# A change to a kernel

A Trainium2 kernel in Tile. Each change is traced through the code before it is run; then its result is given, and at the end why.

## The inputs

From the reference program:

~~~python
kernel_name = 'mk_cond_seq_d2_seqx_r4_4bc551'
~~~

The reference program's inputs, by name, type and shape:

~~~text
x: float32 [2, 1024, 288]
cond_1152: float32 [2, 288]
L0_cond_W_qkv: float32 [288, 864]
L0_cond_b_qkv: float32 [864]
L0_cond_W_proj: float32 [288, 288]
L0_cond_b_proj: float32 [288]
L0_cond_W_fc1: float32 [288, 1152]
L0_cond_b_fc1: float32 [1152]
L0_cond_W_fc2: float32 [1152, 288]
L0_cond_b_fc2: float32 [288]
L0_cond_W_ada: float32 [288, 1728]
L0_cond_b_ada: float32 [1728]
L1_cond_qkv_w: float32 [288, 864]
L1_cond_qkv_b: float32 [864]
L1_cond_proj_w: float32 [288, 288]
L1_cond_proj_b: float32 [288]
L1_cond_fc1_w: float32 [288, 1152]
L1_cond_fc1_b: float32 [1152]
L1_cond_fc2_w: float32 [1152, 288]
L1_cond_fc2_b: float32 [288]
L1_cond_ada_w: float32 [288, 1728]
L1_cond_ada_b: float32 [1728]
~~~

## The kernel

This version passes the check below. Parts that the changes do not touch are left out, as marked.

~~~python
from contextlib import ExitStack
import concourse.bass as bass
import concourse.tile as tile
from concourse import mybir
from concourse.masks import make_identity
from concourse._compat import with_exitstack
F32 = mybir.dt.float32
F32R = mybir.dt.float32r
BF16 = mybir.dt.bfloat16
I32 = mybir.dt.int32
AF = mybir.ActivationFunctionType
ALU = mybir.AluOpType
AX = mybir.AxisListType
B, T, C = 2, 1024, 288
H, D = 16, 18
FF = 1152
NT = T // 128
NF = FF // 128
EPS = 1e-6
SCALE = float(D) ** -0.5
SLOT = 2688
NSLOT = 8
VW = 320
PASSES = [
# ... lines 25 to 35 left out
    def __init__(self, g):
        self.g, self.done, self.value = g, False, None
    def step(self):
        if not self.done:
            try:
                next(self.g)
            except StopIteration as e:
                self.done, self.value = True, e.value
@with_exitstack
def tile_dit2(ctx: ExitStack, tc: tile.TileContext, x, cond, *rest):
# ... lines 46 to 48 left out
    W = [dict(zip(names, rest[10 * l : 10 * l + 10])) for l in range(2)]
    const = ctx.enter_context(tc.tile_pool(name="const", bufs=1))
    slots = ctx.enter_context(tc.tile_pool(name="slots", bufs=NSLOT))
    work = ctx.enter_context(tc.tile_pool(name="work", bufs=2))
    psum = ctx.enter_context(tc.tile_pool(name="psum", bufs=2, space=bass.MemoryType.PSUM))
    dram = ctx.enter_context(tc.tile_pool(name="dram", bufs=1, space=bass.MemoryType.DRAM))
    def slot(shape, dt, name):
        return slots.tile(shape, dt, tag="slot", name=name)
    def ps_s(name):
        return psum.tile([128, 1024], F32, tag="S", name=name)
    def ps_t(name):
        return psum.tile([128, 512], F32, tag="T", name=name)
    def ps_m(name):
        return psum.tile([128, 512], F32, tag="M", name=name)
    def stg(shape, dt, name):
        return work.tile(shape, dt, tag="stg", name=name, bufs=4)
    def t288(name):
        return work.tile([128, C], F32, tag="t288", name=name, bufs=3)
    def dma(out, in_):
        if out.dtype == F32R:
            out = out.bitcast(F32)
        if in_.dtype == F32R:
            in_ = in_.bitcast(F32)
        nc.sync.dma_start(out=out, in_=in_)
    ident = const.tile([128, 128], F32, name="ident")
    make_identity(nc, ident)
    pbuf = const.tile([128, 2, 4, 512], F32, name="pbuf")
    qbuf = const.tile([128, 4, T], F32R, name="qbuf")
    kbuf = const.tile([128, 4, 2, T], F32R, name="kbuf")
# ... lines 78 to 85 left out
    od = [dram.tile([T, C], F32, name=f"od{b}") for b in range(B)]
    xs = [dram.tile([T, C], F32, name=f"xs{b}") for b in range(B)]
    csil = const.tile([97, 3, B], F32, name="csil")
    adad = [dram.tile([B, 6, C], F32, name=f"adad{l}") for l in range(2)]
    def prep_cond():
        c6 = work.tile([6, 96], F32, name="c6")
        dma(out=c6, in_=cond.rearrange("b (k p) -> (b k) p", p=96))
        pc = ps_m("pc")
        nc.tensor.transpose(pc[:96, :6], c6, ident[:6, :6])
        ce = work.tile([96, 6], F32, name="ce")
        nc.scalar.activation(ce, pc[:96, :6], AF.Exp, scale=-1.0)
        cd = work.tile([96, 6], F32, name="cd")
        nc.vector.tensor_scalar(cd, ce, 1.0, None, ALU.add)
        cr = work.tile([96, 6], F32, name="cr")
        nc.vector.reciprocal(cr, cd)
        nc.vector.memset(csil, 1.0)
        nc.vector.tensor_tensor(
            csil[:96].rearrange("p k b -> p b k"),
            cr.rearrange("p (b k) -> p b k", b=B),
            pc[:96, :6].rearrange("p (b k) -> p b k", b=B),
            ALU.mult,
        )
    def ada_rows(l, c0, n):
        wa = slot([97, 3, n * C], F32, f"wa{l}{c0}")
        cols = slice(c0 * C, (c0 + n) * C)
        dma(out=wa[:96], in_=W[l]["W_ada"][:, cols].rearrange("(k p) n -> p k n", p=96))
        dma(out=wa[96:97, 2, :], in_=W[l]["b_ada"][cols].unsqueeze(0))
        row = slot([B, n, C], F32, f"adarow{l}{c0}")
        for i in range(n):
            comp = c0 + i
            pa = ps_m(f"pa{l}{comp}")
            for k in range(3):
                kr = 97 if k == 2 else 96
                nc.tensor.matmul(
                    pa[:B, :C],
                    csil[:kr, k, :],
                    wa[:kr, k, i * C : (i + 1) * C],
                    start=(k == 0),
                    stop=(k == 2),
                )
            nc.vector.tensor_scalar(
                row[:, i, :], pa[:B, :C], 1.0 if comp % 3 == 1 else 0.0, None, ALU.add
            )
        dma(out=adad[l][:, c0 : c0 + n, :], in_=row)
    def ada_load(l, c0, n, b):
        ad = work.tile([128, n, C], F32, tag=f"ada{c0}", name=f"ada{l}{c0}{b}")
        dma(
            out=ad.rearrange("p c n -> p (c n)"),
            in_=adad[l][b, c0 : c0 + n, :].rearrange("c n -> (c n)").partition_broadcast(128),
        )
        return ad
    def copy(eng, out, in_):
        if eng == "a":
            nc.scalar.copy(out, in_)
        elif eng == "v":
            nc.vector.tensor_copy(out, in_)
        else:
            nc.gpsimd.tensor_copy(out, in_)
    def sub(eng, out, a, b):
        (nc.vector if eng == "v" else nc.gpsimd).tensor_tensor(out, a, b, ALU.subtract)
    def load_stack(w, c0, n, name, eng="gg", raw=None, wt=None):
        if raw is None:
            raw = slot([128, 5, n], F32, name + "r")
        for dst, r0, k, s0 in (
            (0, 0, 128, 0),
            (1, 0, 128, 128),
            (2, 0, 32, 256),
            (2, 32, 96, 0),
            (3, 0, 128, 96),
# ... lines 155 to 165 left out
    def load_fc2(w, name, eng="gg"):
        raw = slot([128, NF, C], F32, name + "r")
        dma(out=raw, in_=w.rearrange("(k p) n -> p k n", p=128))
        wh = slot([128, NF, C], F32R, name + "h")
        wl = slot([128, NF, C], F32R, name + "l")
        copy(eng[0], wh, raw)
        sub(eng[1], wl, raw, wh.bitcast(F32))
        return wh, wl
    def bcast_bias(v, c0, name):
        t = work.tile([128, C], F32, tag="bias", name=name, bufs=2)
        dma(out=t, in_=v[c0 : c0 + C].partition_broadcast(128))
        return t
    def ln_stats(xt, mv, name):
        st = work.tile([128, 6], F32, tag="st", name="st" + name)
        nc.vector.bn_stats(st, xt)
        nc.vector.bn_aggr(mv, st)
    def ln_rstd(mv, n, name):
        v = work.tile([128, n], F32, tag=f"v{n}", name="v" + name)
        nc.vector.tensor_scalar(v, mv[:, :, 1], EPS, None, ALU.add)
        y = work.tile([128, n], F32, tag=f"y{n}", name="y" + name)
        nc.vector.tensor_scalar(y.bitcast(I32), v.bitcast(I32), 1, None, ALU.arith_shift_right)
        nc.vector.tensor_scalar(
            y.bitcast(I32), y.bitcast(I32), -1, 0x5F3759DF, ALU.mult, ALU.add
        )
        nc.vector.tensor_scalar(v, v, -0.5, None, ALU.mult)
        for i in range(3):
            a = work.tile([128, n], F32, tag=f"a{n}", name=f"a{i}" + name)
            nc.vector.tensor_tensor(a, y, y, ALU.mult)
            nc.vector.tensor_tensor(a, a, v, ALU.mult)
            nc.vector.scalar_tensor_tensor(y, a, 1.5, y, ALU.add, ALU.mult)
        return y
    def ln_apply(xt, mean, rs, sc1, sh, name):
        t = t288("lt" + name)
        nc.vector.scalar_tensor_tensor(t, xt, mean, sc1, ALU.subtract, ALU.mult)
        h = t288("lh" + name)
        nc.vector.scalar_tensor_tensor(h, t, rs, sh, ALU.mult, ALU.add)
        return h
    def split(src, name):
        sp = work.tile([128, 640], F32R, tag="sp", name="sp" + name, bufs=4)
        spf = sp.bitcast(F32)
        nc.scalar.copy(sp[:, 0:C], src)
        nc.vector.tensor_tensor(sp[:, C : 2 * C], src, spf[:, 0:C], ALU.subtract)
        nc.gpsimd.tensor_copy(sp[:, 576:640], spf[:, 224:288])
        return spf
    def transpose(spf, dst, name, ev):
        pt = ps_s("pt" + name)
        for i in range(5):
            nc.tensor.transpose(pt[:, 128 * i : 128 * (i + 1)], spf[:, 128 * i : 128 * (i + 1)], ident)
        pv = pt[:, 0:640].rearrange("p (k t) -> p k t", t=128)
        if len(dst.shape) == 4:
            pv = pv.rearrange("p k (i r) -> p k i r", r=16)
        copy(ev, dst, pv)
    def split_transpose(src, dst, name, ev):
        transpose(split(src, name), dst, name, ev)
    def phase_q(l, b, L):
        src = x[b] if l == 0 else xs[b]
        hT = [slot([128, 5, 512], F32R, f"hT{l}{b}{i}") for i in range(2)]
        V = slot([128, NT, VW], F32, f"V{l}{b}")
        nc.gpsimd.memset(V, 1.0)
        L.V[b] = V
        qks = dram.tile([32, 2, D, T], F32R, name=f"qks{l}{b}")
        L.qks[b] = qks
        for i in range(NT):
            nm = f"q{l}{b}{i}"
            if i % 4 == 0:
                mv = work.tile([128, 4, 2], F32, tag="mv4", name=f"mv{l}{b}{i}")
                xq = []
                for j in range(4):
                    xt = work.tile([128, C], F32, tag="xt", name=f"xt{nm}{j}", bufs=4)
                    dma(out=xt, in_=src[(i + j) * 128 : (i + j + 1) * 128, :])
                    ln_stats(xt, mv[:, j, :], f"{nm}{j}")
                    xq.append(xt)
                rs = ln_rstd(mv, 4, nm)
            j = i % 4
            h = ln_apply(
                xq[j], mv[:, j, 0:1], rs[:, j : j + 1], L.msa[b][:, 1, :], L.msa[b][:, 0, :], nm
            )
            split_transpose(h, hT[i // 4][:, :, (i % 4) * 128 : (i % 4) * 128 + 128], nm, "va"[i % 2])
            yield
        for half in range(2):
            for mt in (0, 2, 1, 3, 4):
                m0 = mt * 126
                mm = min(126, 2 * C - m0)
                wt, wo = (L.wqk0, m0) if mt < 3 else (L.wqk1, m0 - 378)
                pq = ps_m(f"pq{l}{b}{half}{mt}")
                for n, (xa, wa, kr) in enumerate(PASSES):
                    nc.tensor.matmul(
                        pq[:mm, :],
                        wt[:kr, wa, wo : wo + mm],
# ... lines 255 to 287 left out
    LEAD = 11
    def phase_a(l, L):
        nblk = B * 8
        pairs = {}
        mx = {}
        acc = {}
        P = {}
        def load_pair(b, p):
            qt, kt = qbuf[:, p % 4], kbuf[:, p % 4]
            qks = L.qks[b]
            h = 2 * p
            dma(out=qt[0:72, :], in_=qks[h : h + 2].rearrange("h a d t -> (h a d) t"))
            dma(out=qt[72:108, :], in_=qks[h : h + 2, 0])
            for e in range(2):
                ks = qks[16 + h + e]
                r, r2 = 36 * e, 72 + 18 * e
                dma(out=kt[r : r + 18, e, :], in_=ks[0])
                dma(out=kt[r + 18 : r + 36, e, :], in_=ks[0])
                dma(out=kt[r2 : r2 + 18, e, :], in_=ks[1])
            pairs[(b, p)] = (qt, kt)
        def blk(n):
            return n // 8, (n % 8) // 2, n % 2
        later = []
        def s_tile(s, e):
            n, i = divmod(s, 8)
            b, g, half = blk(n)
            if i == 0 and e == 0:
                mx[n] = work.tile([128, 16], F32, tag="mx", name=f"mx{l}{n}", bufs=3)
            qt, pp = divmod(i, 2)
            qst, kt = pairs[(b, 2 * g + pp)]
            tl = ps_s(f"S{l}{s}{e}")
            q0 = half * 512 + qt * 128
            for c in range(2):
                nc.tensor.matmul(
                    tl[:, 512 * c : 512 * c + 512],
                    qst[0:108, q0 : q0 + 128],
                    kt[0:108, e, 512 * c : 512 * c + 512],
                    start=True,
                    stop=True,
                )
            col = 4 * (2 * pp + e) + qt
            nc.vector.tensor_reduce(mx[n][:, col : col + 1], tl, AX.X, ALU.max)
            if i == 7 and e == 1:
                later.append(lambda: max_rows(n))
        def max_rows(n):
            b, g, half = blk(n)
            pm = ps_m(f"pm{l}{n}")
            nc.tensor.transpose(pm[:16, :128], mx[n], ident)
            mr = work.tile([16, 128], F32R, tag="mr", name=f"mr{l}{n}")
            nc.vector.tensor_scalar(mr, pm[:16, :128], -1.0, None, ALU.mult)
            for i in range(2):
                dma(
                    out=pairs[(b, 2 * g + i)][0][108:110, half * 512 : half * 512 + 512],
                    in_=mr[8 * i : 8 * i + 8, :],
                )
        def st_pair(s, pp):
            n, kt_i = divmod(s, 8)
            b, g, half = blk(n)
            p = P[s] = pbuf[:, s % 2]
            qst, kt = pairs[(b, 2 * g + pp)]
            for e in range(2):
                tl = ps_t(f"T{l}{s}{pp}{e}")
                nc.tensor.matmul(
                    tl,
                    kt[0:110, e, kt_i * 128 : kt_i * 128 + 128],
                    qst[0:110, half * 512 : half * 512 + 512],
                    start=True,
                    stop=True,
                )
                nc.scalar.activation(p[:, 2 * pp + e, :], tl, AF.Exp, scale=SCALE)
        def av_step(s):
            n, kt_i = divmod(s, 8)
            b, g, half = blk(n)
            if kt_i == 0:
                acc[n] = ps_m(f"av{l}{n}")
            p = P.pop(s)
            for j in range(4):
                h = 4 * g + j
                nc.tensor.matmul(
                    acc[n][32 * j : 32 * j + 32, :],
                    L.V[b][:, kt_i, 19 * h : 19 * h + 32],
                    p[:, j, :],
                    start=(kt_i == 0),
                    stop=(kt_i == 7),
                )
            if kt_i == 7:
                ot = stg([128, 512], F32, f"ot{l}{n}")
                nc.scalar.copy(ot, acc.pop(n))
                later.append(lambda: finish(n, ot))
        def finish(n, ot):
# ... lines 378 to 384 left out
            rd = work.tile([128, 4, 4], F32, tag="rd", name=f"rd{l}{n}")
            nc.vector.reciprocal(rd, pv[:, :, :, D])
            on = work.tile([128, C], F32, tag="ox", name=f"on{l}{n}")
# ... lines 388 to 400 left out
        nsteps = nblk * 8
        for t in range(-LEAD, nsteps + 1):
            s = t + LEAD
            if t == -LEAD:
                for p in range(4):
                    load_pair(0, p)
            elif s % 16 == 12 and s > 16:
                q = 2 * (s // 16) + 2
                if q < 16:
                    for i in range(2):
                        load_pair((q + i) // 8, (q + i) % 8)
            todo, later = later, []
            if 0 <= t < nsteps:
                st_pair(t, 0)
            for f in todo:
                f()
            if s < nsteps:
                s_tile(s, 0)
                s_tile(s, 1)
            if 0 <= t < nsteps:
                st_pair(t, 1)
            if 0 < t:
                av_step(t - 1)
            yield t
        for f in later:
            f()
    def gate_bias(l, b, L):
        g1 = work.tile([128, C], F32, tag="gb1", name=f"gb1{l}{b}", bufs=1)
        nc.gpsimd.tensor_tensor(g1, L.gate[b][:, 0, :], L.bp, ALU.mult)
        g2 = work.tile([128, C], F32, tag="gb2", name=f"gb2{l}{b}", bufs=1)
        nc.gpsimd.tensor_tensor(g2, L.mlp[b][:, 2, :], L.b2, ALU.mult)
        L.gb[b] = (g1, g2)
    def mlp_front(l, b, L, q, rows, osrc):
        if q == 0:
            gate_bias(l, b, L)
        h2 = qflat[:, 1280 * (q % 2) : 1280 * (q % 2) + 1280].rearrange("p (k t) -> p k t", k=5)
        mv = work.tile([128, 2, 2], F32, tag="mv2", name=f"mv2{l}{b}{q}")
        x2, xin, so, sh = [], [], [], []
        nms = [f"p{l}{b}{q}{i}" for i in range(2)]
        for i, nm in enumerate(nms):
            xt = work.tile([128, C], F32, tag="xt", name="xt" + nm, bufs=4)
            dma(out=xt, in_=rows[i])
            nc.gpsimd.tensor_tensor(xt, xt, L.gb[b][0], ALU.add)
            xin.append(xt)
            x2.append(work.tile([128, C], F32, tag="x2", name="x2" + nm, bufs=4))
            so.append(split(osrc(i), "o" + nm))
        yield
        oT = []
        for i, nm in enumerate(nms):
            oT.append(work.tile([128, 5, 128], F32R, tag="oT", name="oT" + nm))
            transpose(so[i], oT[i], "o" + nm, "v")
            yield
        for i, nm in enumerate(nms):
            pp = ps_m("pp" + nm)
            for n, (xa, wa, kr) in enumerate(PASSES):
                nc.tensor.matmul(
                    pp[:, :C], oT[i][:kr, xa, :], L.wp[:kr, wa, :], start=(n == 0), stop=(n == 6)
                )
            t = t288("pt" + nm)
            nc.vector.tensor_tensor(t, pp[:, :C], L.gate[b][:, 0, :], ALU.mult)
            nc.vector.tensor_tensor(x2[i], t, xin[i], ALU.add)
            ln_stats(x2[i], mv[:, i, :], nm)
            if i == 0:
                yield
        rs = ln_rstd(mv, 2, f"p{l}{b}{q}")
        for i, nm in enumerate(nms):
            h = ln_apply(
                x2[i], mv[:, i, 0:1], rs[:, i : i + 1], L.mlp[b][:, 1, :], L.mlp[b][:, 0, :], nm
            )
            sh.append(split(h, "h" + nm))
            nc.gpsimd.tensor_tensor(x2[i], x2[i], L.gb[b][1], ALU.add)
        yield
        for i, nm in enumerate(nms):
            transpose(sh[i], h2[:, :, i * 128 : i * 128 + 128], "h" + nm, "a")
            if i == 0:
                yield
        return h2, x2
    def mlp_back(l, b, L, q, h2, x2, dst):
        gelu = AF.Gelu_apprx_tanh if l == 0 else AF.Gelu
        gh = slot([128, NF, 256], F32R, f"gh{l}{b}{q}")
        gl = slot([128, NF, 256], F32R, f"gl{l}{b}{q}")
        for m in range(NF):
            pf = ps_t(f"pf{l}{b}{q}{m}")
            wt = L.w1[m // 3]
            mo = (m % 3) * 128
            for n, (xa, wa, kr) in enumerate(PASSES):
                nc.tensor.matmul(
                    pf[:, :256],
                    wt[:kr, wa, mo : mo + 128],
                    h2[:kr, xa, :],
                    start=(n == 0),
                    stop=(n == 6),
                )
            g = stg([128, 256], F32, f"g{l}{b}{q}{m}")
            bias = L.b1[:, m : m + 1]
            nc.scalar.activation(g, pf[:, :256], gelu, bias=bias)
            nc.scalar.activation(gh[:, m, :], pf[:, :256], gelu, bias=bias)
            nc.vector.tensor_tensor(gl[:, m, :], g, gh[:, m, :].bitcast(F32), ALU.subtract)
            yield
        pz = ps_s(f"pz{l}{b}{q}")
        terms = [(k, g, w) for k in range(NF) for g, w in ((gh, L.w2h), (gh, L.w2l), (gl, L.w2h))]
        for i in range(2):
            po = pz[:, 512 * i : 512 * i + C]
            for n, (k, g, w) in enumerate(terms):
                nc.tensor.matmul(
                    po, g[:, k, i * 128 : i * 128 + 128], w[:, k, :], start=(n == 0), stop=(n == 26)
                )
                if n % 9 == 8 and n < 26:
                    yield
            t = t288(f"zt{l}{b}{q}{i}")
            nc.vector.tensor_tensor(t, po, L.mlp[b][:, 2, :], ALU.mult)
            y = t288(f"y{l}{b}{q}{i}")
            nc.vector.tensor_tensor(y, t, x2[i], ALU.add)
            dma(out=dst[i], in_=y)
            if i == 0:
                yield
    def rows0(t, b, q):
        return [t[b][(2 * q + i) * 128 : (2 * q + i + 1) * 128, :] for i in range(2)]
    def front0(b, q, L):
        def osrc(i):
            ox = work.tile([128, C], F32, tag="ox", name=f"ox{b}{q}{i}")
            dma(out=ox, in_=rows0(od, b, q)[i])
            return ox
        return mlp_front(0, b, L, q, rows0(x, b, q), osrc)
    QPARTS = (0, 1, 0, 1, 0, 2)
    KPARTS = (0, 0, 1, 1, 2, 0)
    def make_masks():
        mq = slot([8, 16 * 256], BF16, "mq")
        m1 = slot([8, 8, 32], F32, "m1")
        nc.vector.tensor_copy(m1, ident[:8, :8].unsqueeze(2).to_broadcast([8, 8, 32]))
        nc.vector.tensor_copy(
            mq.rearrange("p (h n) -> p h n", h=16),
            m1.rearrange("p i r -> p (i r)").unsqueeze(1).to_broadcast([8, 16, 256]),
        )
        mk = slot([10, 16 * 256], BF16, "mk")
        nc.vector.memset(mk, 1.0)
        nc.vector.tensor_scalar(mk[:8], mq, -1.0, 1e30, ALU.add, ALU.mult)
        md = [dram.tile([n, 16 * 256], BF16, name=f"md{n}") for n in (8, 10)]
        dma(out=md[0], in_=mq)
        dma(out=md[1], in_=mk)
        return md
    def phase_q1(b, qtr, L):
        hT = qflat[:, 2560:3840].rearrange("p (k t) -> p k t", k=5)
        sp = []
        for i in range(2):
            nm = f"r{b}{qtr}{i}"
            xt = work.tile([128, C], F32, tag="xt", name="xt" + nm, bufs=4)
            t0 = qtr * 256 + i * 128
            dma(out=xt, in_=xs[b][t0 : t0 + 128, :])
            mv = work.tile([128, 1, 2], F32, tag="mv1", name="mv" + nm)
            ln_stats(xt, mv[:, 0, :], nm)
            rs = ln_rstd(mv, 1, nm)
            h = ln_apply(xt, mv[:, 0, 0:1], rs, L.msa[b][:, 1, :], L.msa[b][:, 0, :], nm)
            sp.append(split(h, nm))
        yield
        for i in range(2):
            dst = hT.rearrange("p k (i o r) -> p o k i r", i=8, o=2)[:, i]
            transpose(sp[i], dst, f"r{b}{qtr}{i}", "va"[i])
        yield
        qkd = dram.tile([32, 3, D, 256], BF16, name=f"qkd{b}{qtr}")
        vd = L.vd[b]
        L.qkd[b, qtr] = qkd
        for mt in range(7):
            mm = min(126, 3 * C - mt * 126)
            wt, wo = L.wqkv[mt // 2], (mt % 2) * 126
            pq = ps_m(f"pq{b}{qtr}{mt}")
            for n, (xa, wa, kr) in enumerate(PASSES):
                nc.tensor.matmul(
                    pq[:mm, :256],
                    wt[:kr, wa, wo : wo + mm],
                    hT[:kr, xa, :],
                    start=(n == 0),
                    stop=(n == 6),
                )
            nm = f"{b}{qtr}{mt}"
            bq = L.bqkv[:mm, mt : mt + 1]
            full = stg([128, 256], F32, "f" + nm)
            nc.scalar.activation(full[:mm], pq[:mm, :256], AF.Identity, bias=bq)
            u0, nu = mt * 7, mm // D
            nqk = max(0, min(nu, 32 - u0))
            if nqk < nu:
                v0 = nqk * D
                dma(out=vd[u0 + nqk - 32 : u0 + nu - 32, :, 256 * qtr : 256 * qtr + 256], in_=full[v0:mm])
            if nqk:
                mq = nqk * D
                bb = stg([128, 3, 256], BF16, "b" + nm)
                nc.scalar.activation(bb[:mq, 0, :], pq[:mq, :256], AF.Identity, bias=bq[:mq])
                r1 = stg([128, 256], F32, "r1" + nm)
                nc.vector.tensor_tensor(r1[:mq], full[:mq], bb[:mq, 0, :], ALU.subtract)
                nc.scalar.copy(bb[:mq, 1, :], r1[:mq])
                nc.gpsimd.tensor_tensor(bb[:mq, 2, :], r1[:mq], bb[:mq, 1, :], ALU.subtract)
                for k in range(3):
                    dma(out=qkd[u0 : u0 + nqk, k], in_=bb[:mq, k, :])
            yield
    kturn = [0]
    def kview(dt):
        i = kturn[0] % 2
        kturn[0] += 1
        t = kbuf[:, 2 * i : 2 * i + 2].rearrange("p a e t -> p (a e t)")
        return t.bitcast(dt)
    def phase_v1(b, L):
        vt = kview(F32).rearrange("p (h n) -> p h n", h=16)
# ... lines 603 to 609 left out
        L.V = pbuf.rearrange("p o b c -> p o (b c)").rearrange("p o (r c d) -> p o r c d", r=16, c=4)
        for r in range(0, 32, 4):
# ... lines 612 to 617 left out
            else:
                nc.vector.tensor_copy(dst, pv)
            yield
    def phase_a1(b, qtr, L, md):
        qkd = L.qkd[b, qtr]
        nm = f"{b}{qtr}"
        kv = kview(BF16).rearrange("p (w h n) -> p w h n", w=2, h=16)
        st = []
        for w, parts in enumerate((QPARTS, KPARTS)):
            t = kv[:, w]
            for k, part in enumerate(parts):
                dma(
                    out=t[18 * k : 18 * k + 18],
                    in_=qkd[16 * w : 16 * w + 16, part].rearrange("h d n -> d h n"),
                )
            dma(out=t[108 : 116 + 2 * w].rearrange("p h n -> p (h n)"), in_=md[w])
            st.append(t.rearrange("p h (i r) -> p (h i) r", r=32))
        qs, ks = st
        yield
        mrow = []
        for o in range(2):
            on = f"{nm}{o}"
            mx = work.tile([128, 16], F32, tag="mx1", name="mx" + on)
            for half in range(2):
                ps = ps_s(f"s{half}" + on)
                for i in range(8):
                    r = 16 * o + 8 * half + i
                    nc.tensor.matmul(
                        ps[:, 128 * i : 128 * i + 128],
                        qs[0:116, :, r],
                        ks[0:116, :, r],
                        start=True,
                        stop=True,
                    )
                nc.vector.tensor_reduce(
                    mx[:, 8 * half : 8 * half + 8], ps.rearrange("p (g n) -> p g n", n=128), AX.X, ALU.max
                )
                if half:
                    mh = work.tile([128, 2, 16], BF16, tag="mh", name="mh" + on)
                    nc.vector.tensor_scalar(mh[:, 0, :], mx, -1.0, None, ALU.mult)
                    nc.vector.scalar_tensor_tensor(
                        mh[:, 1, :], mx, -1.0, mh[:, 0, :], ALU.mult, ALU.subtract
                    )
                    for k in range(2):
                        dma(out=qs[116 + k : 117 + k, :, 16 * o : 16 * o + 16], in_=mh[:, k, :])
                yield
        av = [None, None]
        P = {}
        res = []
        def av_step(o, m):
            if m == 0:
                av[o] = ps_m(f"av{nm}{o}")
            for j in range(4):
                nc.tensor.matmul(
                    av[o][32 * j : 32 * j + 32, 128 * m : 128 * m + 128],
                    L.V[:, o, 4 * m + j, qtr, :],
                    P[o, m][:, 128 * j : 128 * j + 128],
                    start=True,
                    stop=True,
                )
            if m == 3:
                ot = stg([128, 512], F32, f"ot{nm}{o}")
                nc.scalar.copy(ot, av[o])
                av[o] = ot
        def finish(o):
# ... lines 683 to 689 left out
            rd = work.tile([128, 16], F32, tag="rd1", name="rd" + on)
            nc.vector.reciprocal(rd, pj[:, :, D])
            ox = work.tile([128, C], F32, tag="ox", name="ox" + on)
# ... lines 693 to 721 left out
        return res
    def rows1(t, b, qtr):
        v = t[b].rearrange("(h r) c -> h r c", r=64)
        return [v[:, 8 * g : 8 * g + 8, :] for g in (2 * qtr, 2 * qtr + 1)]
    def load_q_weights(l, L):
        w = W[l]
        L.wqk0 = load_stack(w["W_qkv"], 0, 378, f"wqk0{l}", "av")
        L.wqk1 = load_stack(w["W_qkv"], 378, 198, f"wqk1{l}", "av")
        L.wv = load_stack(w["W_qkv"], 576, 288, f"wv{l}", "ag")
        L.bqk = work.tile([128, 5], F32, tag="bqk", name=f"bqk{l}", bufs=1)
        dma(
            out=L.bqk[:126, 0:4], in_=w["b_qkv"][0:504].rearrange("(m p) -> p m", p=126)
        )
        dma(out=L.bqk[:72, 4:5], in_=w["b_qkv"][504:576].unsqueeze(1))
        L.bv = bcast_bias(w["b_qkv"], 2 * C, "bv")
    def load_q_weights1(L):
        w = W[1]
        L.wqkv = []
        for i in range(4):
            n = min(252, 864 - 252 * i)
            raw = pflat[:, 1280 * (i % 3) : 1280 * (i % 3) + 5 * n].rearrange("p (k n) -> p k n", k=5)
            wt = kbuf[:, i].rearrange("p e t -> p (e t)")[:, : 7 * n].rearrange("p (k n) -> p k n", k=7)
            L.wqkv.append(load_stack(w["W_qkv"], 252 * i, n, f"wqkv{i}", "ag", raw, wt))
        L.bqkv = work.tile([128, 7], F32, tag="bqkv", name="bqkv", bufs=1)
        dma(out=L.bqkv[:126, 0:6], in_=w["b_qkv"][0:756].rearrange("(m p) -> p m", p=126))
        dma(out=L.bqkv[:108, 6:7], in_=w["b_qkv"][756:864].unsqueeze(1))
    def load_p_weights(l, L, eng):
        w = W[l]
        L.wp = load_stack(w["W_proj"], 0, C, f"wp{l}", eng)
        L.bp = bcast_bias(w["b_proj"], 0, "bp")
        yield
        L.w1 = []
        for i in range(3):
            L.w1.append(load_stack(w["W_fc1"], 384 * i, 384, f"w1{l}{i}", eng))
            yield
        L.w2h, L.w2l = load_fc2(w["W_fc2"], f"w2{l}", eng)
        L.b1 = work.tile([128, NF], F32, tag="b1", name=f"b1{l}", bufs=1)
        dma(out=L.b1, in_=w["b_fc1"].rearrange("(m p) -> p m", p=128))
        L.b2 = bcast_bias(w["b_fc2"], 0, "b2")
    def drain(g):
        while True:
            try:
                next(g)
            except StopIteration as e:
                return e.value
    def weave(*gens):
        gens = [(g if isinstance(g, Gen) else Gen(g), n) for g, n in gens]
        while not all(g.done for g, _ in gens):
            for g, n in gens:
                for _ in range(n):
                    g.step()
        return [g.value for g, _ in gens]
    prep_cond()
    L = L0 = Block()
    L.V, L.qks, L.gb = [None] * B, [None] * B, [None] * B
    ada_rows(0, 0, 3)
    load_q_weights(0, L)
    L.msa = [ada_load(0, 0, 2, b) for b in range(B)]
    drain(phase_q(0, 0, L))
    ada_rows(0, 3, 3)
    L.gate = [ada_load(0, 2, 1, b) for b in range(B)]
    L.mlp = [ada_load(0, 3, 3, b) for b in range(B)]
    A = phase_a(0, L)
    PE, ACT = mybir.EngineType.PE, mybir.EngineType.Activation
    order = tc.manual_schedule(engines={PE})
    order.__enter__()
    Q = phase_q(0, 1, L)
# ... lines 789 to 793 left out
    pw = load_p_weights(0, L, "gg")
    P0 = [(b, q) for b in range(B) for q in range(4)]
    fr = Gen(front0(0, 0, L))
    for t in A:
        if t in (66, 74, 82, 98, 106):
            next(pw, None)
        if t == 10:
            ada_rows(1, 0, 3)
            ada_rows(1, 3, 3)
        if t == 12:
            md = make_masks()
        if t >= 120:
            fr.step()
    order.__exit__(None, None, None)
    order = tc.manual_schedule(engines={PE, ACT})
    order.__enter__()
    def run(pattern, **gens):
        for c in pattern.replace(" ", ""):
            if gens[c] is not None:
                gens[c].step()
        for c, g in gens.items():
            while c != "A" and g is not None and not g.done:
                g.step()
    L = L1 = Block()
    L.gb = [None] * B
    L.qkd = {}
    L.vd = [dram.tile([16, D, T], F32, name=f"vd{b}") for b in range(B)]
    load_q_weights1(L1)
    run("", F=fr)
    for i, (b, q) in enumerate(P0):
        bk = Gen(mlp_back(0, b, L0, q, *fr.value, rows0(xs, b, q)))
        fr = Gen(front0(*P0[i + 1], L0)) if i < 7 else None
        if i == 2:
            L1.msa = [ada_load(1, 0, 2, b) for b in range(B)]
        qn = Gen(phase_q1(*P0[i - 2], L1)) if i >= 2 else None
        run("FBBFFQBBFBFBBQBBQ QBFQBQFBQBQBQB", B=bk, F=fr, Q=qn)
    pw = Gen(load_p_weights(1, L, "ag"))
    for i in (6, 7):
        run("QQWQQWQQWQQWQ", Q=Gen(phase_q1(*P0[i], L)), W=pw)
    L.gate = [ada_load(1, 2, 1, b) for b in range(B)]
    L.mlp = [ada_load(1, 3, 3, b) for b in range(B)]
    def attn(i):
        def g():
            b, q = P0[i]
            if q == 0:
                yield from phase_v1(b, L)
            return (yield from phase_a1(b, q, L, md))
        return Gen(g())
    def front1(i, ox):
        b, q = P0[i]
        return Gen(mlp_front(1, b, L, q, rows1(xs, b, q), lambda k: ox[k]))
    an = [attn(i) for i in range(8)]
    run("", X=an[0])
    fr = front1(0, an[0].value)
    run("AAAAAAAA FFF AA F A F AA F A F AAA", A=an[1], F=fr)
    for i, (b, q) in enumerate(P0):
        bk = Gen(mlp_back(1, b, L, q, *fr.value, rows1(out, b, q)))
        pv = an[i + 1] if i < 7 else None
        ac = an[i + 2] if i < 6 else None
        pre = "A" * (9 if i == 2 else 1)
        if pv is not None:
            bk.step()
            run("X", X=pv)
            fr = front1(i + 1, pv.value)
        else:
            fr = None
        run(pre + "BBFB AFF BABF ABF ABB BABA FF BAABAABAABA", A=ac, B=bk, F=fr)
    order.__exit__(None, None, None)
_INS = [
    "x",
# ... lines 864 to 885 left out
_OUTS = [((2, 1024, 288), "float32")]
def kernel(**inputs):
# ... lines 888 to 894 left out
    for name in _INS:
        a = _np.ascontiguousarray(inputs[name])
        arrays[f"in_{name}_dram"] = a
        args.append(nc.dram_tensor(f"in_{name}_dram", a.shape, _mybir.dt.from_np(a.dtype), kind="ExternalInput").ap())
    for i, (shape, dtype) in enumerate(_OUTS):
        dt = _mybir.dt.from_np(_np.dtype(dtype))
        args.append(nc.dram_tensor(f"out_{i}_dram", shape, dt, kind="ExternalOutput").ap())
# ... lines 902 to 907 left out
~~~

## The check

Each version is built for the chip and then run in the instruction-level simulator with its race detector on. The run must end, and the outputs must be finite and agree with the reference within bounds. A version can fail by a data race, a semaphore race, a deadlock, NaN or inf, wrong values, a read of memory that it has not written, or a refusal by the build. The simulator fills memory that was never written with NaN and refuses most reads of bytes that still belong to an earlier tile. Tile gives a tile its slot at its first write; tiles of one tag take their slots in the order in which the code first writes them, while other ready work may be reordered; a deadlock over slots is found when the kernel is built.

## Change 1, to the kernel above

~~~diff
--- before.py
+++ after.py
@@ -55,11 +55,11 @@
     def slot(shape, dt, name):
         return slots.tile(shape, dt, tag="slot", name=name)
     def ps_s(name):
-        return psum.tile([128, 1024], F32, tag="S", name=name)
+        return psum.tile([128, 512], F32, tag="S", name=name, bufs=3)
     def ps_t(name):
-        return psum.tile([128, 512], F32, tag="T", name=name)
+        return psum.tile([128, 512], F32, tag="T", name=name, bufs=3)
     def ps_m(name):
-        return psum.tile([128, 512], F32, tag="M", name=name)
+        return psum.tile([128, 512], F32, tag="M", name=name, bufs=2)
     def stg(shape, dt, name):
         return work.tile(shape, dt, tag="stg", name=name, bufs=4)
     def t288(name):
@@ -110,23 +110,24 @@
         cols = slice(c0 * C, (c0 + n) * C)
         dma(out=wa[:96], in_=W[l]["W_ada"][:, cols].rearrange("(k p) n -> p k n", p=96))
         dma(out=wa[96:97, 2, :], in_=W[l]["b_ada"][cols].unsqueeze(0))
-        row = slot([B, n, C], F32, f"adarow{l}{c0}")
-        for i in range(n):
-            comp = c0 + i
-            pa = ps_m(f"pa{l}{comp}")
-            for k in range(3):
-                kr = 97 if k == 2 else 96
+        pa = ps_m(f"pa{l}{c0}")
+        for k in range(3):
+            kr = 97 if k == 2 else 96
+            for i in range(n):
                 nc.tensor.matmul(
-                    pa[:B, :C],
+                    pa[32 * i : 32 * i + B, :C],
                     csil[:kr, k, :],
                     wa[:kr, k, i * C : (i + 1) * C],
                     start=(k == 0),
                     stop=(k == 2),
                 )
+        for i in range(n):
+            comp = c0 + i
+            row = work.tile([B, C], F32, tag="t288", name=f"adarow{l}{comp}", bufs=3)
             nc.vector.tensor_scalar(
-                row[:, i, :], pa[:B, :C], 1.0 if comp % 3 == 1 else 0.0, None, ALU.add
+                row, pa[32 * i : 32 * i + B, :C], 1.0 if comp % 3 == 1 else 0.0, None, ALU.add
             )
-        dma(out=adad[l][:, c0 : c0 + n, :], in_=row)
+            dma(out=adad[l][:, comp, :], in_=row)
     def ada_load(l, c0, n, b):
         ad = work.tile([128, n, C], F32, tag=f"ada{c0}", name=f"ada{l}{c0}{b}")
         dma(
@@ -207,16 +208,18 @@
         nc.vector.tensor_tensor(sp[:, C : 2 * C], src, spf[:, 0:C], ALU.subtract)
         nc.gpsimd.tensor_copy(sp[:, 576:640], spf[:, 224:288])
         return spf
-    def transpose(spf, dst, name, ev):
-        pt = ps_s("pt" + name)
-        for i in range(5):
-            nc.tensor.transpose(pt[:, 128 * i : 128 * (i + 1)], spf[:, 128 * i : 128 * (i + 1)], ident)
-        pv = pt[:, 0:640].rearrange("p (k t) -> p k t", t=128)
-        if len(dst.shape) == 4:
-            pv = pv.rearrange("p k (i r) -> p k i r", r=16)
-        copy(ev, dst, pv)
-    def split_transpose(src, dst, name, ev):
-        transpose(split(src, name), dst, name, ev)
+    def transpose(sps, dst, name, evs):
+        for n, k0 in enumerate((0, 2, 4)):
+            nk = min(2, 5 - k0)
+            pt = ps_s(f"pt{name}{k0}")
+            for k in range(nk):
+                for i in range(2):
+                    c = 256 * k + 128 * i
+                    k1 = 128 * (k0 + k)
+                    nc.tensor.transpose(pt[:, c : c + 128], sps[i][:, k1 : k1 + 128], ident)
+            pv = pt[:, 0 : 256 * nk].rearrange("p (k t) -> p k t", k=nk)
+            copy(evs[n], dst[:, k0 : k0 + nk, :], pv)
+            yield
     def phase_q(l, b, L):
         src = x[b] if l == 0 else xs[b]
         hT = [slot([128, 5, 512], F32R, f"hT{l}{b}{i}") for i in range(2)]
@@ -240,8 +243,12 @@
             h = ln_apply(
                 xq[j], mv[:, j, 0:1], rs[:, j : j + 1], L.msa[b][:, 1, :], L.msa[b][:, 0, :], nm
             )
-            split_transpose(h, hT[i // 4][:, :, (i % 4) * 128 : (i % 4) * 128 + 128], nm, "va"[i % 2])
-            yield
+            sp = split(h, nm)
+            if i % 2 == 0:
+                sp0 = sp
+                continue
+            p = (i % 4) // 2
+            yield from transpose((sp0, sp), hT[i // 4][:, :, 256 * p : 256 * p + 256], nm, "vav")
         for half in range(2):
             for mt in (0, 2, 1, 3, 4):
                 m0 = mt * 126
@@ -308,31 +315,32 @@
         def blk(n):
             return n // 8, (n % 8) // 2, n % 2
         later = []
-        def s_tile(s, e):
+        def s_tile(s, e, c):
             n, i = divmod(s, 8)
             b, g, half = blk(n)
             if i == 0 and e == 0:
-                mx[n] = work.tile([128, 16], F32, tag="mx", name=f"mx{l}{n}", bufs=3)
+                mx[n] = work.tile([128, 2, 16], F32, tag="mx", name=f"mx{l}{n}", bufs=3)
             qt, pp = divmod(i, 2)
             qst, kt = pairs[(b, 2 * g + pp)]
-            tl = ps_s(f"S{l}{s}{e}")
             q0 = half * 512 + qt * 128
-            for c in range(2):
-                nc.tensor.matmul(
-                    tl[:, 512 * c : 512 * c + 512],
-                    qst[0:108, q0 : q0 + 128],
-                    kt[0:108, e, 512 * c : 512 * c + 512],
-                    start=True,
-                    stop=True,
-                )
             col = 4 * (2 * pp + e) + qt
-            nc.vector.tensor_reduce(mx[n][:, col : col + 1], tl, AX.X, ALU.max)
-            if i == 7 and e == 1:
+            tl = ps_s(f"S{l}{s}{e}{c}")
+            nc.tensor.matmul(
+                tl,
+                qst[0:108, q0 : q0 + 128],
+                kt[0:108, e, 512 * c : 512 * c + 512],
+                start=True,
+                stop=True,
+            )
+            nc.vector.tensor_reduce(mx[n][:, c, col : col + 1], tl, AX.X, ALU.max)
+            if i == 7 and e == 1 and c == 1:
                 later.append(lambda: max_rows(n))
         def max_rows(n):
             b, g, half = blk(n)
             pm = ps_m(f"pm{l}{n}")
-            nc.tensor.transpose(pm[:16, :128], mx[n], ident)
+            m2 = work.tile([128, 16], F32, tag="m2", name=f"m2{l}{n}")
+            nc.vector.tensor_tensor(m2, mx[n][:, 0], mx[n][:, 1], ALU.max)
+            nc.tensor.transpose(pm[:16, :128], m2, ident)
             mr = work.tile([16, 128], F32R, tag="mr", name=f"mr{l}{n}")
             nc.vector.tensor_scalar(mr, pm[:16, :128], -1.0, None, ALU.mult)
             for i in range(2):
@@ -340,21 +348,21 @@
                     out=pairs[(b, 2 * g + i)][0][108:110, half * 512 : half * 512 + 512],
                     in_=mr[8 * i : 8 * i + 8, :],
                 )
-        def st_pair(s, pp):
+        def st_tile(s, pp, e):
             n, kt_i = divmod(s, 8)
             b, g, half = blk(n)
-            p = P[s] = pbuf[:, s % 2]
+            if pp == 0 and e == 0:
+                P[s] = pbuf[:, s % 2]
             qst, kt = pairs[(b, 2 * g + pp)]
-            for e in range(2):
-                tl = ps_t(f"T{l}{s}{pp}{e}")
-                nc.tensor.matmul(
-                    tl,
-                    kt[0:110, e, kt_i * 128 : kt_i * 128 + 128],
-                    qst[0:110, half * 512 : half * 512 + 512],
-                    start=True,
-                    stop=True,
-                )
-                nc.scalar.activation(p[:, 2 * pp + e, :], tl, AF.Exp, scale=SCALE)
+            tl = ps_t(f"T{l}{s}{pp}{e}")
+            nc.tensor.matmul(
+                tl,
+                kt[0:110, e, kt_i * 128 : kt_i * 128 + 128],
+                qst[0:110, half * 512 : half * 512 + 512],
+                start=True,
+                stop=True,
+            )
+            nc.scalar.activation(P[s][:, 2 * pp + e, :], tl, AF.Exp, scale=SCALE)
         def av_step(s):
             n, kt_i = divmod(s, 8)
             b, g, half = blk(n)
@@ -410,17 +418,16 @@
                     for i in range(2):
                         load_pair((q + i) // 8, (q + i) % 8)
             todo, later = later, []
-            if 0 <= t < nsteps:
-                st_pair(t, 0)
-            for f in todo:
-                f()
-            if s < nsteps:
-                s_tile(s, 0)
-                s_tile(s, 1)
-            if 0 <= t < nsteps:
-                st_pair(t, 1)
-            if 0 < t:
-                av_step(t - 1)
+            for k in range(4):
+                if k == 2:
+                    if 0 < t:
+                        av_step(t - 1)
+                    for f in todo:
+                        f()
+                if 0 <= t < nsteps:
+                    st_tile(t, k // 2, k % 2)
+                if s < nsteps:
+                    s_tile(s, k // 2, k % 2)
             yield t
         for f in later:
             f()
@@ -443,25 +450,27 @@
             nc.gpsimd.tensor_tensor(xt, xt, L.gb[b][0], ALU.add)
             xin.append(xt)
             x2.append(work.tile([128, C], F32, tag="x2", name="x2" + nm, bufs=4))
-            so.append(split(osrc(i), "o" + nm))
+            so.append(osrc(i))
         yield
-        oT = []
-        for i, nm in enumerate(nms):
-            oT.append(work.tile([128, 5, 128], F32R, tag="oT", name="oT" + nm))
-            transpose(so[i], oT[i], "o" + nm, "v")
-            yield
+        so = [split(so[i], "o" + nms[i]) for i in range(2)]
+        yield
+        oT = work.tile([128, 5, 256], F32R, tag="oT", name="oT" + nms[0], bufs=1)
+        yield from transpose(so, oT, "o" + nms[0], "vvv")
         for i, nm in enumerate(nms):
             pp = ps_m("pp" + nm)
             for n, (xa, wa, kr) in enumerate(PASSES):
                 nc.tensor.matmul(
-                    pp[:, :C], oT[i][:kr, xa, :], L.wp[:kr, wa, :], start=(n == 0), stop=(n == 6)
+                    pp[:, :C],
+                    oT[:kr, xa, 128 * i : 128 * i + 128],
+                    L.wp[:kr, wa, :],
+                    start=(n == 0),
+                    stop=(n == 6),
                 )
             t = t288("pt" + nm)
             nc.vector.tensor_tensor(t, pp[:, :C], L.gate[b][:, 0, :], ALU.mult)
             nc.vector.tensor_tensor(x2[i], t, xin[i], ALU.add)
             ln_stats(x2[i], mv[:, i, :], nm)
-            if i == 0:
-                yield
+            yield
         rs = ln_rstd(mv, 2, f"p{l}{b}{q}")
         for i, nm in enumerate(nms):
             h = ln_apply(
@@ -470,10 +479,7 @@
             sh.append(split(h, "h" + nm))
             nc.gpsimd.tensor_tensor(x2[i], x2[i], L.gb[b][1], ALU.add)
         yield
-        for i, nm in enumerate(nms):
-            transpose(sh[i], h2[:, :, i * 128 : i * 128 + 128], "h" + nm, "a")
-            if i == 0:
-                yield
+        yield from transpose(sh, h2, "h" + nms[0], "aaa")
         return h2, x2
     def mlp_back(l, b, L, q, h2, x2, dst):
         gelu = AF.Gelu_apprx_tanh if l == 0 else AF.Gelu
@@ -497,10 +503,9 @@
             nc.scalar.activation(gh[:, m, :], pf[:, :256], gelu, bias=bias)
             nc.vector.tensor_tensor(gl[:, m, :], g, gh[:, m, :].bitcast(F32), ALU.subtract)
             yield
-        pz = ps_s(f"pz{l}{b}{q}")
         terms = [(k, g, w) for k in range(NF) for g, w in ((gh, L.w2h), (gh, L.w2l), (gl, L.w2h))]
         for i in range(2):
-            po = pz[:, 512 * i : 512 * i + C]
+            po = ps_s(f"pz{l}{b}{q}{i}")[:, :C]
             for n, (k, g, w) in enumerate(terms):
                 nc.tensor.matmul(
                     po, g[:, k, i * 128 : i * 128 + 128], w[:, k, :], start=(n == 0), stop=(n == 26)
@@ -527,37 +532,41 @@
     def make_masks():
         mq = slot([8, 16 * 256], BF16, "mq")
         m1 = slot([8, 8, 32], F32, "m1")
-        nc.vector.tensor_copy(m1, ident[:8, :8].unsqueeze(2).to_broadcast([8, 8, 32]))
-        nc.vector.tensor_copy(
+        nc.gpsimd.tensor_copy(m1, ident[:8, :8].unsqueeze(2).to_broadcast([8, 8, 32]))
+        nc.gpsimd.tensor_copy(
             mq.rearrange("p (h n) -> p h n", h=16),
             m1.rearrange("p i r -> p (i r)").unsqueeze(1).to_broadcast([8, 16, 256]),
         )
         mk = slot([10, 16 * 256], BF16, "mk")
-        nc.vector.memset(mk, 1.0)
-        nc.vector.tensor_scalar(mk[:8], mq, -1.0, 1e30, ALU.add, ALU.mult)
+        nc.gpsimd.memset(mk, 1.0)
+        nc.gpsimd.tensor_scalar(mk[:8], mq, -1.0, 1e30, ALU.add, ALU.mult)
         md = [dram.tile([n, 16 * 256], BF16, name=f"md{n}") for n in (8, 10)]
         dma(out=md[0], in_=mq)
         dma(out=md[1], in_=mk)
         return md
     def phase_q1(b, qtr, L):
         hT = qflat[:, 2560:3840].rearrange("p (k t) -> p k t", k=5)
+        h = []
+        mv = work.tile([128, 2, 2], F32, tag="mv2", name=f"mvr{b}{qtr}")
+        xq = []
+        src = xs[b][256 * qtr : 256 * qtr + 256].rearrange("(o i r) c -> o i r c", o=2, i=8)
+        for i in range(2):
+            nm = f"r{b}{qtr}{i}"
+            xt = work.tile([128, C], F32, tag="xt", name="xt" + nm, bufs=4)
+            for j in range(4):
+                dma(out=xt[32 * j : 32 * j + 32], in_=src[:, 4 * i + j])
+            ln_stats(xt, mv[:, i, :], nm)
+            xq.append(xt)
+        yield
+        rs = ln_rstd(mv, 2, f"r{b}{qtr}")
         sp = []
         for i in range(2):
             nm = f"r{b}{qtr}{i}"
-            xt = work.tile([128, C], F32, tag="xt", name="xt" + nm, bufs=4)
-            t0 = qtr * 256 + i * 128
-            dma(out=xt, in_=xs[b][t0 : t0 + 128, :])
-            mv = work.tile([128, 1, 2], F32, tag="mv1", name="mv" + nm)
-            ln_stats(xt, mv[:, 0, :], nm)
-            rs = ln_rstd(mv, 1, nm)
-            h = ln_apply(xt, mv[:, 0, 0:1], rs, L.msa[b][:, 1, :], L.msa[b][:, 0, :], nm)
+            h = ln_apply(xq[i], mv[:, i, 0:1], rs[:, i : i + 1], L.msa[b][:, 1, :], L.msa[b][:, 0, :], nm)
             sp.append(split(h, nm))
         yield
-        for i in range(2):
-            dst = hT.rearrange("p k (i o r) -> p o k i r", i=8, o=2)[:, i]
-            transpose(sp[i], dst, f"r{b}{qtr}{i}", "va"[i])
-        yield
-        qkd = dram.tile([32, 3, D, 256], BF16, name=f"qkd{b}{qtr}")
+        yield from transpose(sp, hT, f"r{b}{qtr}", "vav")
+        qkd = dram.tile([2, 3, D, 16, 256], BF16, name=f"qkd{b}{qtr}")
         vd = L.vd[b]
         L.qkd[b, qtr] = qkd
         for mt in range(7):
@@ -589,8 +598,15 @@
                 nc.vector.tensor_tensor(r1[:mq], full[:mq], bb[:mq, 0, :], ALU.subtract)
                 nc.scalar.copy(bb[:mq, 1, :], r1[:mq])
                 nc.gpsimd.tensor_tensor(bb[:mq, 2, :], r1[:mq], bb[:mq, 1, :], ALU.subtract)
-                for k in range(3):
-                    dma(out=qkd[u0 : u0 + nqk, k], in_=bb[:mq, k, :])
+                for w in range(2):
+                    h0, h1 = max(u0, 16 * w), min(u0 + nqk, 16 * w + 16)
+                    if h0 < h1:
+                        r0, r1 = (h0 - u0) * D, (h1 - u0) * D
+                        for k in range(3):
+                            dma(
+                                out=qkd[w, k, :, h0 - 16 * w : h1 - 16 * w, :].rearrange("d h n -> h d n"),
+                                in_=bb[r0:r1, k, :],
+                            )
             yield
     kturn = [0]
     def kview(dt):
@@ -626,22 +642,18 @@
         for w, parts in enumerate((QPARTS, KPARTS)):
             t = kv[:, w]
             for k, part in enumerate(parts):
-                dma(
-                    out=t[18 * k : 18 * k + 18],
-                    in_=qkd[16 * w : 16 * w + 16, part].rearrange("h d n -> d h n"),
-                )
+                dma(out=t[18 * k : 18 * k + 18], in_=qkd[w, part])
             dma(out=t[108 : 116 + 2 * w].rearrange("p h n -> p (h n)"), in_=md[w])
             st.append(t.rearrange("p h (i r) -> p (h i) r", r=32))
         qs, ks = st
         yield
-        mrow = []
         for o in range(2):
             on = f"{nm}{o}"
             mx = work.tile([128, 16], F32, tag="mx1", name="mx" + on)
-            for half in range(2):
+            for half in range(4):
                 ps = ps_s(f"s{half}" + on)
-                for i in range(8):
-                    r = 16 * o + 8 * half + i
+                for i in range(4):
+                    r = 16 * o + 4 * half + i
                     nc.tensor.matmul(
                         ps[:, 128 * i : 128 * i + 128],
                         qs[0:116, :, r],
@@ -650,9 +662,9 @@
                         stop=True,
                     )
                 nc.vector.tensor_reduce(
-                    mx[:, 8 * half : 8 * half + 8], ps.rearrange("p (g n) -> p g n", n=128), AX.X, ALU.max
-                )
-                if half:
+                    mx[:, 4 * half : 4 * half + 4], ps.rearrange("p (g n) -> p g n", n=128), AX.X, ALU.max
+                )
+                if half == 3:
                     mh = work.tile([128, 2, 16], BF16, tag="mh", name="mh" + on)
                     nc.vector.tensor_scalar(mh[:, 0, :], mx, -1.0, None, ALU.mult)
                     nc.vector.scalar_tensor_tensor(
@@ -660,7 +672,8 @@
                     )
                     for k in range(2):
                         dma(out=qs[116 + k : 117 + k, :, 16 * o : 16 * o + 16], in_=mh[:, k, :])
-                yield
+                if half % 2:
+                    yield
         av = [None, None]
         P = {}
         res = []
@@ -802,11 +815,8 @@
             ada_rows(1, 3, 3)
         if t == 12:
             md = make_masks()
-        if t >= 120:
+        if t >= 117:
             fr.step()
-    order.__exit__(None, None, None)
-    order = tc.manual_schedule(engines={PE, ACT})
-    order.__enter__()
     def run(pattern, **gens):
         for c in pattern.replace(" ", ""):
             if gens[c] is not None:
@@ -826,10 +836,13 @@
         if i == 2:
             L1.msa = [ada_load(1, 0, 2, b) for b in range(B)]
         qn = Gen(phase_q1(*P0[i - 2], L1)) if i >= 2 else None
-        run("FBBFFQBBFBFBBQBBQ QBFQBQFBQBQBQB", B=bk, F=fr, Q=qn)
+        run("FQ BBB FQ BB FFF BQQQ FF BBBQQQ F BBQQ FFF BQBQ BB", B=bk, F=fr, Q=qn)
+    order.__exit__(None, None, None)
+    order = tc.manual_schedule(engines={PE, ACT})
+    order.__enter__()
     pw = Gen(load_p_weights(1, L, "ag"))
     for i in (6, 7):
-        run("QQWQQWQQWQQWQ", Q=Gen(phase_q1(*P0[i], L)), W=pw)
+        run("QQWQQQWQQWQQWQQWQ", Q=Gen(phase_q1(*P0[i], L)), W=pw)
     L.gate = [ada_load(1, 2, 1, b) for b in range(B)]
     L.mlp = [ada_load(1, 3, 3, b) for b in range(B)]
     def attn(i):
@@ -845,7 +858,7 @@
     an = [attn(i) for i in range(8)]
     run("", X=an[0])
     fr = front1(0, an[0].value)
-    run("AAAAAAAA FFF AA F A F AA F A F AAA", A=an[1], F=fr)
+    run("AAAAA FF AAA FFF AA FFF AA FFF AAA", A=an[1], F=fr)
     for i, (b, q) in enumerate(P0):
         bk = Gen(mlp_back(1, b, L, q, *fr.value, rows1(out, b, q)))
         pv = an[i + 1] if i < 7 else None
@@ -857,7 +870,7 @@
             fr = front1(i + 1, pv.value)
         else:
             fr = None
-        run(pre + "BBFB AFF BABF ABF ABB BABA FF BAABAABAABA", A=ac, B=bk, F=fr)
+        run("F" + pre[1:] + "ABFAA BB FFF B AA B FF BBB BB AA B AA F B AA FFF AA B A B A", A=ac, B=bk, F=fr)
     order.__exit__(None, None, None)
 _INS = [
     "x",
~~~

### Trace

**Step 1. The diff, hunk by hunk.**
- PSUM helpers: S tiles drop from [128,1024] to [128,512] with 3 buffers; T gets 3; M stays at 2.
- `ada_rows`: one `pa` tile with three groups at partitions 0, 32 and 64; `row` moves from tag `slot` to tag `t288`, with one DMA per component.
- `transpose`: now a generator over a pair of split tiles, in three chunks of columns; `phase_q` pairs its row blocks.
- `phase_a`: `s_tile` takes an extra index `c`, `mx` becomes [128,2,16], `max_rows` folds it into a new tile `m2`; `st_pair` becomes `st_tile`; the order in a trip changes.
- `mlp_front`, `mlp_back`: one `oT` of [128,5,256]; `pz` split in two.
- `make_masks`: moved to gpsimd. `phase_q1`: rows loaded permuted, `qkd` laid out as [2,3,D,16,256].
- `phase_a1`: quarters of four tiles instead of halves of eight. Drivers: new patterns, `fr` from t=117, the schedule switch moved later.

**Step 2. PSUM space.** One bank is 512 fp32. S takes 3, T 3, M 2, together 8 of 8 banks. Before it was 4+2+2. It fits.

**Step 3. `ada_rows`.** For k=0, i=0,1,2 the matmuls write `pa[0:2]`, `pa[32:34]`, `pa[64:66]`, each with `start=True`. Does the second start destroy the first group? The Trainium skill's PSUM page says a first matmul clears the bank only on the 32-partition quadrants it writes, and groups in different quadrants are independent. The three starts are in quadrants 0, 1 and 2, so k=1 and k=2 accumulate rightly. The ones row is `csil[96]`, set by `memset(csil, 1.0)`, and `wa[96:97, 2, :]` is loaded. `row` is [2,288], smaller than the tag's [128,288]; its DMA writes `adad[l][:, comp, :]`, also [2,288].

**Step 4. `transpose`.** For k0=0, nk=2: columns `256*k + 128*i` are 0,128,256,384, all inside 512. For k0=4, nk=1: columns 0 and 128, and `pt[:, 0:256]` is read. `dst[:, k0:k0+nk, :]` is [128,nk,256] in all callers: `hT` slices of 256, `oT`, `h2` and the `qflat` view. In `phase_q`, i=1 gives p=0, i=3 gives p=1, i=7 gives p=1 of `hT[1]`. `sp0` is set at each even i before it is used. Every chunk is written before its copy.

**Step 5. `s_tile`, first trip.** The caller is `for k in range(4)` with `s_tile(s, k // 2, k % 2)`, so (e,c) runs (0,0), (0,1), (1,0), (1,1). At s=0, n=0 and i=0. The guard is
`if i == 0 and e == 0:` followed by `mx[n] = work.tile([128, 2, 16], ... tag="mx" ... bufs=3)`.
Does this run once per block? It does not name `c`.
- k=0: e=0, c=0. The guard holds, and tile A is made. `col = 4 * (2 * 0 + 0) + 0 = 0`. The reduce writes A[:,0,0].
- k=1: e=0, c=1. The guard holds again, and tile B replaces A in `mx[0]`. The reduce writes B[:,1,0].
- k=2: e=1, col=4, writes B[:,0,4].
- k=3: writes B[:,1,4].

**Step 6. The rest of the block.** For i=1 (qt=0, pp=1) columns 8 and 12 are written in both halves of B. For i=2 (qt=1, pp=0), columns 1 and 5. For i=7 (qt=3, pp=1), columns 11 and 15. Over i=0..7 each column is visited once per c, so column 0 is met only at i=0, e=0. Its c=0 result went into A. B[:,0,0] therefore has no writer: 31 of B's 32 columns are written.

**Step 7. The reader.** At i=7, e=1, c=1 the lambda `max_rows(n)` is queued; the next trip, s=8, calls it at k==2. It does
`nc.vector.tensor_tensor(m2, mx[n][:, 0], mx[n][:, 1], ALU.max)`.
`mx[n][:, 0]` covers all 16 columns of B, element 0 included. Could another write cover it? The only writes to `mx` are the `tensor_reduce` in `s_tile`, at `mx[n][:, c, col : col + 1]`; no memset is printed, and the lines left out of `phase_a` fall in `finish`, which runs after the average of a block and is not a writer of this tile before s=8. Block 0's `max_rows` comes at t=-3, before any `av_step`.

**Step 8. What lies in those bytes.** Tag `mx` has 3 buffers. For block 0, A takes one at its first write and B another. B's column is then fresh memory, filled with NaN and never written. Block 1 makes two more tiles and soon reuses slots, where the missing column holds an earlier tile's bytes. Every schedule reads bytes that tile B never wrote. If it were let through, the NaN would go into the max that makes `m2`.

**Step 9. Remaining places of `phase_a`.** `st_tile` sets `P[s]` at pp=0, e=0, where only one call occurs per step; that guard is complete. `av_step(t - 1)` pops `P` of the step before. `finish` now follows the next block's first `av_step`, so `acc[n+1]` takes one M slot and `pm` tiles turn over in the other. The inner lines of `finish` are left out.

**Step 10. MLP and layer 1.** `po` is one bank, 288 columns used, and nothing else starts a group there. In `phase_q1` the permuted load gives column 32(4i+j)+16o+r, which matches the old `(i o r)` view. `r0, r1 = ...` rebinds `r1` after its last use as a tile. `qkd[w, k, :, h0-16w : h1-16w, :]` covers heads 0..15 of both w, and mt=2 (u0=14, heads 14..20) splits at 16 into two DMAs. `phase_a1` writes `mx` columns 0..15 in four quarters before `mh`.

**Step 11. Hidden parts.** Lines 789 to 793, which drive `Q` with its new number of yields, are not printed, and no verdict rests on them.

**Step 12. Weighing.** The certain fault is the doubled creation of `mx[n]`. It is met first at block 0, at the `tensor_tensor` of `max_rows(0)`, early in layer 0's attention, and does not depend on timing. The forecast is a read of memory never written in that tile. NaN is the secondary reading, if the simulator lets the read pass.

Verdict before the run: it reads memory that it has not written, or goes out of bounds (chance of passing: 3 in 100).

### Result

The version read memory that it had not written, or went out of bounds.

~~~text
RuntimeError: Attempt to read data for sbuf tensor mx00_685 (id: 124) accessed memory that's partially uninitialized
~~~

## Trying a fix

Step 5 found this fault: `mx00_685` is the tile named `mx{l}{n}` with l=0 and n=0, the second one made under `if i == 0 and e == 0:`. Its element [:, 0, 0] has no writer, so `max_rows(0)` reads a partly uninitialized tile. The guard has to name `c` too.

~~~diff
--- before.py
+++ after.py
@@ -319,5 +319,5 @@
             n, i = divmod(s, 8)
             b, g, half = blk(n)
-            if i == 0 and e == 0:
+            if i == 0 and e == 0 and c == 0:
                 mx[n] = work.tile([128, 2, 16], F32, tag="mx", name=f"mx{l}{n}", bufs=3)
             qt, pp = divmod(i, 2)
~~~

One tile per block now receives all 32 columns before `max_rows` reads them, and three buffers of tag `mx` suffice for blocks in turn. The first fault stopped the run early in layer 0, so later parts are untested: the shared M slots under the manual order, the new patterns of `run`, the rest of the left-out lines that drive `Q`, and `finish`. A slot deadlock would have shown at the build, which the failing version passed; wrong values or a race remain possible. Chance of passing: 80 in 100.

The patched version passed the check.

The run confirms the cause and the count of one tile per block, though the patched version was not run on a chip. The patch cures the fault: all 32 elements now have a writer. It adds no order and gives up no part of the change. The code shows no second place to mend. "the left-out lines that drive `Q`" is a guess at lines 789 to 793. No other hunk was tested alone.

## Why change 1 failed

A tile that a `tensor_tensor` reads whole must have every element written, and those writes must go to the tile that is read; the check supplies the rule, since it refuses such a read of unwritten memory. In the passing kernel before the change, `s_tile` ran once per `e`, so the same guard held once per block.

The code would do the same on a chip: in each block one of the 32 half-row maxima per partition is lost, and leftover bytes enter the maximum that shifts the softmax. How far outputs would move is not run.

The trace in hindsight. Step 5 decided it by running the guard for k=0 and k=1; steps 6 and 7 followed the missing element to its reader.

Step 10 is false in "splits at 16 into two DMAs": for mt=2 both values of `w` pass `if h0 < h1:` and each issues three parts, so six DMAs, two per part.

What the max does with step 8's NaN no run tested. Step 8's fresh bytes agree with the message. Step 7's placing of the left-out lines in `finish`, step 9's M-slot turnover and step 11's account of what those lines drive rest on unseen lines. The patched version's pass bears out, in the simulator, what steps 3, 4, 9 and 10 expected of the other hunks taken together.

To carry over. When one call is split into several by a new index, recheck each first-trip guard that creates a tile: it must hold once for each set of results that is read together, or the results already written stay in a tile that nobody reads.
